# Two adaptively normalised transformer blocks, the second with a four-expert MLP

A Trainium2 kernel in raw Bass, and a series of changes to it. Each change is traced through the code, then its result is given.

Each of two layers normalises `X`, projects queries, keys and values, runs attention over 16 head pairs, and then adds a dense MLP (layer 0) or a four-expert MLP (layer 1). The attention is a software pipeline of halves numbered from -3: PE transposes the `qk` parts of a later pair, computes scores twice (once for the row maxima, once for the exponentials) and forms head outputs, while ACT exponentiates and copies banks out and Vector reduces maxima and scales results. Halves 4 to 11 run in a hardware loop and the rest are unrolled. PE, ACT and Vector share eight PSUM banks, with `TRB` (bank 7) serving the key, query and `oS` transposes. Each engine runs its own instruction stream, and only counted semaphore waits order them.

## The inputs

The reference program's inputs, by name, type and shape:

~~~text
x: float32 [2, 512, 144]
cond_1152: float32 [2, 144]
L0_cond_ln1_w: float32 [144]
L0_cond_ln1_b: float32 [144]
L0_cond_wq: float32 [144, 144]
L0_cond_wk: float32 [144, 144]
L0_cond_wv: float32 [144, 144]
L0_cond_wo: float32 [144, 144]
L0_cond_wo_b: float32 [144]
L0_cond_ln2_w: float32 [144]
L0_cond_ln2_b: float32 [144]
L0_cond_fc1_w: float32 [144, 576]
L0_cond_fc1_b: float32 [576]
L0_cond_fc2_w: float32 [576, 144]
L0_cond_fc2_b: float32 [144]
L0_cond_ada_w: float32 [144, 864]
L0_cond_ada_b: float32 [864]
L1_cond_w_adaln: float32 [144, 864]
L1_cond_b_adaln: float32 [864]
L1_cond_w_qkv: float32 [144, 432]
L1_cond_b_qkv: float32 [432]
L1_cond_w_proj: float32 [144, 144]
L1_cond_b_proj: float32 [144]
L1_cond_w_gate: float32 [144, 4]
L1_cond_w1: float32 [4, 144, 576]
L1_cond_b1: float32 [4, 576]
L1_cond_w2: float32 [4, 576, 144]
L1_cond_b2: float32 [4, 144]
~~~

## The kernel

This version passes the check below. Parts that the changes do not touch are left out, as marked.

~~~python
import concourse.bass as bass
from concourse import mybir
from contextlib import ExitStack
fp32 = mybir.dt.float32
bf16 = mybir.dt.bfloat16
ALU = mybir.AluOpType
ACT = mybir.ActivationFunctionType
AX = mybir.AxisListType
P = 128
B, S, D = 2, 512, 144
T = S // P
C = B * T
NH, HD = 16, 9
G4 = 4
NHG = NH // G4
NPAIR = B * NH // 2
DT = D - P
NPART = 6
TR_ = NPART * DT
TB_ = TR_ + 3
HID = 4 * D
E = 4
NM0 = -(-HID // P)
NM1 = E * HID // P
PW = 64
MXC = NPART * HD
NN = 2 * D + 2 * TR_
NG = 4 * D
NA = 4 * NN + NG
EPS = (1e-5, 1e-6)
Q_PART = ((0, 1, 2), (3, 4), (5,))
K_PART = ((0, 3, 5), (1, 4), (2,))
def two_blocks(nc, x, cond_t, consts, ada, rows, wqkv, w_tails, wo, w1, we_tails, w2, out):
    ctx = ExitStack()
    with ctx:
        def sb(name, shape, dt=fp32):
            return ctx.enter_context(nc.sbuf_tensor(name, shape, dt))
        def sem(name):
            return ctx.enter_context(nc.semaphore(name))
        A_PROB, A_KT, A_QT, A_QK = 0, 16384, 16384 + 8192, 16384 + 8192 + 4096
        arena = sb("arena", [P, A_QK + 8192])
        def f32(off, n):
            return arena[:, off:off + n]
        def b16(off, n):
            return arena[:, off:off + n].bitcast(bf16)
# ... lines 46 to 76 left out
        NW = 2 * 3 * D + HID + E
        w_src = f32(A_QT, NW)
        NS = NW - 3 * D
# ... lines 80 to 83 left out
        NE = E * HID
# ... lines 85 to 94 left out
        X = sb("X", [P, C, D])
# ... lines 96 to 107 left out
        NC_ = (P, 4, 4, 4, NM0 + NM1, E)
# ... lines 109 to 136 left out
        ps = ctx.enter_context(nc.psum_tensor("ps", [P, 8, 512], fp32))
        psb = [ps[:, n, :].bitcast(bf16) for n in range(8)]
        TRB, PVB = 7, 6
        NAMES = """x_in0 x_in1 cond_in consts_in ada1_in adat_in adag_in adar_in gb_in wo_in w2d_in wq_in wt_in
# ... lines 141 to 146 left out
        AT = """st ex sm mx nstep tq tk evq evk pv oev ot on vs spv spa spp qz""".split()
        a = [{n: sem(f"{n}{l}") for n in AT} for l in range(2)]
        block = ctx.enter_context(nc.Block())
        def pos(i, k):
            q, r = divmod(k, 4)
            hg = i + q
            return min(max(hg, 0), NHG - 1) if isinstance(i, int) else hg, r // 2, r % 2
        LOOP0, LOOPN = 4, 8
        def halves(eng, half, start):
            for h in range(start, LOOP0):
                half(0, h, True)
            with eng.Fori(0, LOOPN // 4) as i:
                for k in range(LOOP0, LOOP0 + 4):
                    half(i, k, False)
            for h in range(LOOP0 + LOOPN, NPAIR):
                half(0, h, True)
        def has(i, k, peeled, lo=0):
            return not peeled or lo <= 4 * i + k < NPAIR
        @block.sync
        def _(sp):
# ... lines 167 to 183 left out
            sp.dma_start(e_src[0:TR_, :], we_tails).then_inc(s["et_in"], 16)
            sp.wait_ge(a[1]["tq"], NPAIR)
            sp.dma_start(w1e, w1[0:P, HID:HID + NE]).then_inc(s["we_in"], 16)
            sp.dma_start(w2e, w2[HID:HID + NE, :].rearrange("(m p) d -> p m d", p=P)).then_inc(s["we_in"], 16)
# ... lines 188 to 198 left out
                def put(g):
                    return qk[:, kq, b, :, bass.ds(hg * G4, G4), g * HD:(g + 1) * HD]
                yield v4, r4, put, where
        @block.gpsimd
        def _(pool):
            def rstd(n, b):
                pool.wait_ge(s["ln_ve"], 2 * n + b + 1)
                pool.tensor_tensor(ln4[:, 1, b, :], ln4[:, 0, b, :], minus_half[:, :], ALU.pow).then_inc(s["ln_y"], 1)
# ... lines 207 to 233 left out
            def fold_fc2():
                pool.wait_ge(s["w2d_in"], 32)
                for b in range(B):
                    for m in range(NM0):
                        r = P if m < NM0 - 1 else HID - P * (NM0 - 1)
                        pool.tensor_tensor(w2g[0:r, b, m, :], w2g[0:r, 1, m, :], graw[0:r, 1, b, :], ALU.mult).then_inc(s["gated"], 1)
            def add_bias(n):
                for c in range(C):
                    pool.tensor_tensor(X[:, c, :], X[:, c, :], gbias[:, c // T, n, :], ALU.add).then_inc(s["xb"], 1)
            for l in range(2):
                q = a[l]
                def stage_v(i, u, first):
                    if not first:
                        pool.wait_ge(q["pv"], 8 * i + 4 * u - 4)
                    v = qkv[:, u * T:(u + 1) * T, bass.ds(2 * D + i * (G4 * HD), G4 * HD)]
                    pool.tensor_copy(vS[:, u, :, :, 1:1 + HD], v.rearrange("p t (h d) -> p t h d", h=G4)).then_inc(q["vs"], 1)
# ... lines 250 to 264 left out
                def round_of(i):
                    for u in range(B):
                        split_group(i, u, 2 * i + (u - 2))
                        stage_v(i - 1, u, False)
                for u in range(B):
                    pool.wait_ge(s["qkv_ev"], 8 * l + 4 * u + 4)
                    split_group(1, u, u)
                    stage_v(0, u, True)
# ... lines 273 to 295 left out
        def _(act):
# ... lines 297 to 301 left out
            def modulate(n, b):
                if n == 0:
                    act.wait_ge(s["mod_v"], 6)
                elif n == 1:
                    act.wait_ge(s["mod_v"], MODV)
                act.wait_ge(s["ln_zt"], 4 * n + 2 * b + 1)
                act.activation(hT[:, b, :], ps[:, b, :], ACT.Identity,
                               scale=ab_m[:, n // 2, n % 2, 0, b:b + 1],
                               bias=ab_m[:, n // 2, n % 2, 1, b:b + 1]).then_inc(s["ln_ht"], 1)
                act.wait_ge(s["ln_zt"], 4 * n + 2 * b + 2)
                for d in (t_a, t_h):
                    act.activation(d[0:TR_, b, :], ps[0:TR_, 2 + b, :], ACT.Identity,
                                   scale=ab_t[:, n // 2, n % 2, 0, b:b + 1],
                                   bias=ab_t[:, n // 2, n % 2, 1, b:b + 1]).then_inc(s["ln_tail"], 1)
            act.wait_ge(s["wt_in"], 16)
            act.activation(w_a[0:TR_, 0:3 * D], w_src[0:TR_, 0:3 * D], ACT.Copy).then_inc(s["wt_p"], 1)
            for l in range(2):
# ... lines 319 to 325 left out
                def copies(b, kq, where):
                    v4 = qkv[:, b * T:(b + 1) * T, kq * D:kq * D + G4 * HD].rearrange("p t (h d) -> p t h d", h=G4)
                    act.wait_ge(s["qkv_ev"], 8 * l + 4 * b + 4)
                    for g in where[0][1:]:
                        act.activation(qk[:, kq, b, :, 0:G4, g * HD:(g + 1) * HD], v4, ACT.Copy).then_inc(q["spa"], 1)
                    act.wait_ge(q["spv"], 8 * b + 4 * kq + 2)
                    g = where[1][1]
                    act.activation(qk[:, kq, b, :, 0:G4, g * HD:(g + 1) * HD],
                                   spl[:, kq].rearrange("p t (h d) -> p t h d", h=G4), ACT.Copy).then_inc(q["spa"], 1)
                def projected(lo, hi):
                    for c in range(lo, hi):
                        act.wait_ge(s["qkv_mm"], 8 * l + c + 1)
                        act.activation(qkv[:, c, :], ps[:, QKV_BANK[c], 0:3 * D], ACT.Copy).then_inc(s["qkv_ev"], 1)
                def outputs_out(g):
                    act.wait_ge(q["pv"], 4 * g + 4)
                    act.activation(oS[:, :], ps[:, PVB, :], ACT.Copy).then_inc(q["oev"], 1)
                def half(i, k, peeled):
                    hg, b, pp = pos(i, k)
                    for j in range(T):
                        if has(i, k, peeled):
                            if j == 0 and not (peeled and 4 * i + k < 4):
                                act.wait_ge(q["pv"], 8 * i + 2 * (k - pp) - 4)
                            act.wait_ge(q["st"], 16 * i + 4 * k + j + 1)
                            act.activation(prob[:, b, 2 * pp:2 * pp + 2, j, :], ps[:, 2 * (j % 2):2 * (j % 2) + 2, :],
                                           ACT.Exp, scale=1.0 / 3.0).then_inc(q["ex"], 1)
                        if j == 0 and k % 2 == 0 and (not peeled or 4 <= 4 * i + k):
                            outputs_out(2 * i + (k - 4) // 2)
                        if j == 0 and peeled and k == NPAIR - 1:
                            outputs_out(6)
                        if j == 0 and has(i, k + 3, peeled):
                            hg3, b3, p3 = pos(i, k + 3)
                            act.wait_ge(q["tk"], 4 * i + k + 4)
                            if l == 0 and peeled and k == -3:
                                act.wait_ge(s["kt_zero"], 2)
                                act.wait_ge(s["wt_v"], 4)
                            for hh in range(2):
                                act.activation(kT[64 * hh:64 * hh + 64, b3, bass.ds(4 * hg3 + 2 * p3 + hh, 1), :],
                                               psb[TRB][64 * hh:64 * hh + 64, 0:S].rearrange("p (a s) -> p a s", a=1),
                                               ACT.Copy).then_inc(q["evk"], 1)
                            act.activation(qT[:, b3, bass.ds(2 * hg3 + p3, 1), :],
                                           psb[TRB][:, S:2 * S].rearrange("p (a s) -> p a s", a=1),
                                           ACT.Copy).then_inc(q["evk"], 1)
                projected(0, T)
                copies(0, 0, Q_PART)
                copies(0, 1, K_PART)
                if l == 1:
                    modulate(2, 1)
                half(0, -3, True)
                half(0, -2, True)
                projected(T, C)
                copies(1, 0, Q_PART)
                copies(1, 1, K_PART)
                half(0, -1, True)
                if l == 0:
                    for n in range(3):
                        w = min(3, 8 - 3 * n) * D
                        act.wait_ge(s["gate_mm"], min(3 * n + 3, 8))
                        to = (we_tail[:, :].bitcast(fp32)[:, n * w:(n + 1) * w] if n < 2 else
                              g_last[:, :, :].rearrange("p b d -> p (b d)"))
                        act.activation(to, ps[:, GATE_BANK[n], 0:w], ACT.Copy).then_inc(s["gates_a"], 1)
                halves(act, half, 0)
                outputs_out(7)
                for b in range(B):
# ... lines 389 to 393 left out
                if l == 0:
                    for n in range(B * NM0):
                        b, m = divmod(n, NM0)
                        r = P if m < NM0 - 1 else HID - P * (NM0 - 1)
                        act.wait_ge(s["fc1_mm"], n + 1)
                        act.activation(hm0[0:r, b, m, :], ps[0:r, 4 + n % 4, :], ACT.Gelu, bias=b1c[0:r, m:m + 1]).then_inc(s["gelu"], 1)
                        if n == NM0 - 1:
                            modulate(1, 1)
                else:
                    for n in range(B * NM1):
                        b, m = divmod(n, NM1)
# ... lines 405 to 413 left out
        def _(v):
            def parts_of_weights(src, ta, tb, tc, dst, name, at, rows=TR_):
                v.tensor_copy(ta, src).then_inc(s[name], 1)
                v.wait_ge(s[name], at + 1)
                v.scalar_tensor_tensor(tb, ta, pick[0:rows, 2:3], src, ALU.mult, ALU.add).then_inc(s[name], 1)
                v.wait_ge(s[name], at + 2)
                v.tensor_copy(tc, tb).then_inc(s[name], 1)
                v.wait_ge(s[name], at + 3)
                v.scalar_tensor_tensor(dst, tc, pick[0:rows, 3:4], tb, ALU.mult, ALU.add).then_inc(s[name], 1)
# ... lines 423 to 433 left out
            def stats(n, b):
                for t in range(T):
                    if n == 0:
                        v.wait_ge(s[f"x_in{b}"], 16)
                    else:
                        v.wait_ge(s["x_new"], 8 * (n - 1) + b * T + t + 1)
                    v.bn_stats(st6[:, b, t, :], X[:, b * T + t, :]).then_inc(s["ln_stats"], 1)
                for t in range(T):
                    v.wait_ge(s["ln_stats"], 8 * n + 4 * b + t + 1)
                    v.bn_aggr(mv[:, b, t, :], st6[:, b, t, :]).then_inc(s["ln_aggr"], 1)
                v.wait_ge(s["ln_aggr"], 8 * n + 4 * b + 4)
                v.tensor_scalar(ln4[:, 0, b, :], mv[:, b, :, 1], EPS[n // 2], None, ALU.add).then_inc(s["ln_ve"], 1)
            def normalise(n, b):
                v.wait_ge(s["ln_y"], 2 * n + b + 1)
                for t in range(T):
                    v.tensor_scalar(z[:, b, t, 0:P], X[:, b * T + t, 0:P], mv[:, b, t, 0:1], ln4[:, 1, b, t:t + 1],
                                    ALU.subtract, ALU.mult).then_inc(s["ln_z"], 1)
                for t in range(T):
                    v.tensor_scalar(z[:, b, t, P:P + TR_].rearrange("p (g d) -> p g d", g=NPART),
                                    X[:, b * T + t, P:D].rearrange("p (g d) -> p g d", g=1).to_broadcast([P, NPART, DT]),
                                    mv[:, b, t, 0:1], ln4[:, 1, b, t:t + 1],
                                    ALU.subtract, ALU.mult).then_inc(s["ln_z"], 1)
            def tails(n, b):
                at = 6 * n + 3 * b
                v.wait_ge(s["ln_tail"], 4 * n + 2 * b + 2)
                v.scalar_tensor_tensor(t_b[0:TR_, b, :], t_a[0:TR_, b, :], pick[0:TR_, 0:1], t_h[0:TR_, b, :],
                                       ALU.mult, ALU.add).then_inc(s["ln_r"], 1)
                v.wait_ge(s["ln_r"], at + 1)
                v.tensor_copy(t_c[0:TR_, b, :], t_b[0:TR_, b, :]).then_inc(s["ln_r"], 1)
                v.wait_ge(s["ln_r"], at + 2)
                v.scalar_tensor_tensor(hR[0:TR_, b, :], t_c[0:TR_, b, :], pick[0:TR_, 1:2], t_b[0:TR_, b, :],
                                       ALU.mult, ALU.add).then_inc(s["ln_r"], 1)
            def modulation0(n, at):
                halves_ = ((sc1_m, ab_m, cm, 0, P), (sc1_t, ab_t, ct, 16, TR_))
                bank = 4 if n == 0 else 7
                for sc, ab, col, o, r in halves_:
                    v.tensor_scalar(sc[:, n, :], ps[0:r, bank, o + (2 * n + 1) * B:o + (2 * n + 2) * B], 1.0, None, ALU.add).then_inc(s["mod_v"], 1)
# ... lines 471 to 475 left out
            def modulation1():
                for ab, o, r in ((ab_m, 0, P), (ab_t, 16, TR_)):
                    cols = ps[0:r, 3, o + 4 * B:o + 8 * B].rearrange("p (n m b) -> p n m b", n=2, m=2)
                    v.tensor_scalar(ab[:, 1, :, 0, :], cols[:, :, 1, :], 1.0, None, ALU.add).then_inc(s["mod_v"], 1)
                    v.tensor_copy(ab[:, 1, :, 1, :], cols[:, :, 0, :]).then_inc(s["mod_v"], 1)
            def split_tails(at, lo, hi):
                cs, n = slice(lo, hi), hi - lo
                parts_of_weights(w_src[0:TB_, cs], w_a[0:TB_, 0:n], w_b[0:TB_, 0:n], w_c[0:TB_, 0:n], w_tail[0:TB_, cs], "wt_v", at, TB_)
# ... lines 484 to 500 left out
            for l in range(2):
                q = a[l]
                if l == 0:
                    tails(0, 0)
                    tails(0, 1)
                    v.wait_ge(s["mod_mm"], 2)
                    modulation0(1, 6)
# ... lines 508 to 513 left out
                    v.tensor_copy(cb_t[0:DT + 1], c_t[:, 4, :].rearrange("p (b o) -> p b o", o=1).to_broadcast([DT + 1, B, P])).then_inc(s["cb_v"], 1)
                def first_group(b):
                    v.wait_ge(s["qkv_ev"], 8 * l + 4 * b + 4)
                    for kq, where in ((0, Q_PART), (1, K_PART)):
                        at = 8 * b + 4 * kq
                        v4 = qkv[:, b * T:(b + 1) * T, kq * D:kq * D + G4 * HD].rearrange("p t (h d) -> p t h d", h=G4)
                        r4 = spl[:, kq].rearrange("p t (h d) -> p t h d", h=G4)
                        def put(g):
                            return qk[:, kq, b, :, 0:G4, g * HD:(g + 1) * HD]
                        v.tensor_copy(put(where[0][0]), v4).then_inc(q["spv"], 1)
                        v.wait_ge(q["spv"], at + 1)
                        if b == 1:
                            v.wait_ge(q["spa"], 3 * (kq + 1))
                        v.tensor_tensor(r4, v4, put(where[0][0]), ALU.subtract).then_inc(q["spv"], 1)
                        v.wait_ge(q["spv"], at + 2)
                        v.tensor_copy(put(where[1][0]), r4).then_inc(q["spv"], 1)
                        v.wait_ge(q["spv"], at + 3)
                        v.tensor_tensor(put(where[2][0]), r4, put(where[1][0]), ALU.subtract).then_inc(q["spv"], 1)
                def over_sum(g):
                    v.wait_ge(q["ot"], g + 1)
                    v.reciprocal(rc[:, :, :], ps[:, TRB, :].rearrange("p (t h c) -> p t h c", t=T, h=G4)[:, :, :, 0]).then_inc(q["on"], 1)
                def scaled(g, hg, b):
                    v.wait_ge(q["on"], 2 * g + 1)
                    v.tensor_tensor(o_tok[:, b * T:(b + 1) * T, bass.ds(hg * (G4 * HD), G4 * HD)].rearrange("p t (h d) -> p t h d", h=G4),
                                    ps[:, TRB, :].rearrange("p (t h c) -> p t h c", t=T, h=G4)[:, :, :, 1:1 + HD],
                                    rc[:, :, :].rearrange("p t (h o) -> p t h o", o=1).to_broadcast([P, T, G4, HD]),
                                    ALU.mult).then_inc(q["on"], 1)
                def half(i, k, peeled):
                    n4 = 4 * i + k
                    hg1, b1, p1 = pos(i, k + 1)
                    qm = qk[:, 0, b1, :, bass.ds(4 * hg1 + 2 * p1, 2), :]
                    m1 = mx[:, (k + 1) % 2]
                    do_q = has(i, k + 1, peeled)
                    at = 16 * i + 4 * (k + 1)
                    do_o = k % 2 == 1 and (not peeled or 5 <= n4 < NPAIR - 1)
                    if do_o:
                        over_sum(2 * i + (k - 5) // 2)
                    for n in range(8):
                        if has(i, k + 2, peeled):
                            v.wait_ge(q["sm"], 32 * i + 8 * (k + 2) + n + 1)
                            v.reduce_max(mx[:, k % 2, n // 2, n % 2:n % 2 + 1], ps[:, 4 + n % 2, :], AX.X).then_inc(q["mx"], 1)
                        if peeled and k == -1 and n == 3:
                            first_group(1)
                        if do_o and n == 0:
                            scaled(2 * i + (k - 5) // 2, *pos(i, k - 5)[0:2])
                        if do_q and n == 0:
                            v.wait_ge(q["mx"], 32 * i + 8 * (k + 1) + 8)
                            v.tensor_scalar(qm[:, :, :, MXC], m1, -1.0, None, ALU.mult).then_inc(q["nstep"], 1)
                        if do_q and n == 1:
                            v.wait_ge(q["nstep"], at + 1)
                            v.scalar_tensor_tensor(nmx[:, :, :], m1, -1.0, qm[:, :, :, MXC], ALU.mult, ALU.subtract).then_inc(q["nstep"], 1)
                        if do_q and n == 2:
                            v.wait_ge(q["nstep"], at + 2)
                            v.tensor_copy(qm[:, :, :, MXC + 1], nmx[:, :, :]).then_inc(q["nstep"], 1)
                        if do_q and n == 3:
                            v.wait_ge(q["nstep"], at + 3)
                            v.tensor_tensor(qm[:, :, :, MXC + 2], nmx[:, :, :], qm[:, :, :, MXC + 1], ALU.subtract).then_inc(q["nstep"], 1)
                        if do_q and n == 5:
                            v.wait_ge(q["tq"], n4 + 2)
                            v.tensor_copy(qT[:, b1, bass.ds(2 * hg1 + p1, 1), :],
                                          psb[TRB][:, 0:S].rearrange("p (a s) -> p a s", a=1)).then_inc(q["evq"], 1)
                    if peeled and n4 >= NPAIR - 2:
                        g = n4 - NPAIR + 7
                        over_sum(g)
                        scaled(g, g // 2, g % 2)
                first_group(0)
                if l == 1:
                    tails(2, 1)
                half(0, -3, True)
                half(0, -2, True)
                if l == 0:
                    v.wait_ge(s["mod_mm"], 3)
                    modulation1()
                def projected(b):
                    for c in range(b * T, (b + 1) * T):
                        v.wait_ge(s["proj_mm"], 8 * l + c + 1)
                        v.wait_ge(s["xb"], 16 * l + c + 1)
                        v.tensor_tensor(X[:, c, :], ps[:, 4 + 2 * b + c % 2, 0:D], X[:, c, :], ALU.add).then_inc(s["x_new"], 1)
                halves(v, half, -1)
                v.wait_ge(s["o_tr"], 4 * l + 2)
                v.tensor_copy(oTt[0:DT, 0, :], ps[0:DT, 2, :]).then_inc(s["oTt_ev"], 1)
                over_sum(7)
                scaled(7, 3, 1)
                n = 2 * l + 1
                projected(0)
                stats(n, 0)
                projected(1)
                normalise(n, 0)
                stats(n, 1)
                tails(n, 0)
                normalise(n, 1)
                if l == 1:
                    tails(3, 1)
                else:
                    def expert_tails(lo, hi):
                        for e in range(lo, hi):
                            cs = slice(e * HID, (e + 1) * HID)
                            if e:
                                v.wait_ge(s["et_v"], 4 * e)
                            parts_of_weights(e_src[0:TR_, cs], e_a[0:TR_], e_b[0:TR_], e_c[0:TR_], we_tail[0:TR_, cs], "et_v", 4 * e)
                    def mlp_out(b):
                        for c in range(b * T, (b + 1) * T):
                            v.wait_ge(s["fc2_mm"], c + 1)
                            v.wait_ge(s["xb"], 8 + c + 1)
                            v.tensor_tensor(X[:, c, :], ps[:, b + 2 * (c % 2), 0:D], X[:, c, :], ALU.add).then_inc(s["x_new"], 1)
                    v.wait_ge(s["et_in"], 16)
                    v.wait_ge(s["gated"], GATED)
                    expert_tails(0, 3)
                    tails(1, 1)
                    mlp_out(0)
                    stats(2, 0)
                    expert_tails(3, E)
                    normalise(2, 0)
                    tails(2, 0)
                    mlp_out(1)
                    stats(2, 1)
                    normalise(2, 1)
            v.memset(below[:, :, :], 0.0).then_inc(s["bias2"], 1)
# ... lines 632 to 642 left out
            def chain(ins):
                nonlocal r
                ins.then_inc(s["moe_acc"], 1)
                r += 1
                v.wait_ge(s["moe_acc"], r)
# ... lines 648 to 664 left out
            for e in range(E):
                for c in range(C):
                    if e == 0:
                        v.tensor_scalar(acc[:, c, :], b2_row[:, 0, :], cw[:, c, 0:1], None, ALU.mult).then_inc(s["bias2"], 1)
                    else:
                        v.wait_ge(s["bias2"], E + (e - 1) * C + c + 1)
                        v.scalar_tensor_tensor(acc[:, c, :], b2_row[:, e, :], cw[:, c, e:e + 1], acc[:, c, :],
# ... lines 672 to 686 left out
        def _(pe):
            mm = nc.tensor.matmul
            def columns(l, n):
                bank = (4, 7, 3, 3)[2 * l + n]
                o = 0 if (l, n) == (0, 0) else NG + (2 * l + n) * NN
                for m in range(2):
                    at = (4 * l + 2 * n + m) * B
                    cs = slice(o + m * D, o + m * D + P)
                    mm(ps[:, bank, at:at + B], ada_m[:, cs], c_m[:, 4, :], start=True, stop=False)
                    mm(ps[:, bank, at:at + B], ada_t[0:DT + 1, cs], c_t[:, 4, :], start=False, stop=True)
                for m in range(2):
                    at = 16 + (4 * l + 2 * n + m) * B
                    cs = slice(o + 2 * D + m * TR_, o + 2 * D + (m + 1) * TR_)
                    mm(ps[0:TR_, bank, at:at + B], ada_m[:, cs], c_m[:, 4, :], start=True, stop=False)
                    last = mm(ps[0:TR_, bank, at:at + B], ada_t[0:DT + 1, cs], c_t[:, 4, :], start=False, stop=True)
                return last
            pe.wait_ge(s["ada1_in"], 16)
            pe.wait_ge(s["adat_in"], 16)
            pe.wait_ge(s["silu_v"], 6)
            columns(0, 0).then_inc(s["mod_mm"], 1)
            def gate_rows(lo, hi):
                pe.wait_ge(s["cb_v"], 2)
                pe.wait_ge(s["adag_in"], 16)
                for n in range(lo, hi):
                    g, b = divmod(n, B)
                    if n >= 6:
                        pe.wait_ge(s["qkv_ev"], C)
                    cs = slice(NN + g * D, NN + (g + 1) * D)
                    to = ps[:, GATE_BANK[n // 3], (n % 3) * D:(n % 3 + 1) * D]
                    mm(to, cb_m[:, b, :], ada_m[:, cs], start=True, stop=False)
                    last = mm(to, cb_t[0:DT + 1, b, :], ada_t[0:DT + 1, cs], start=False, stop=True)
                last.then_inc(s["gate_mm"], hi - lo)
            def transpose_z(n, b):
                pe.wait_ge(s["ln_z"], 16 * n + 8 * b + 4)
                if n == 0:
                    pe.wait_ge(s["consts_in"], 16)
# ... lines 723 to 729 left out
            def normed(n, b):
                pe.wait_ge(s["ln_ht"], 2 * n + b + 1)
                pe.wait_ge(s["ln_r"], 3 * (2 * n + b + 1))
            for l in range(2):
                q = a[l]
                if l == 0:
# ... lines 736 to 741 left out
                    pe.wait_ge(s["mod_v"], 6)
                else:
                    pe.wait_ge(s["gelu"], B * NM0)
                    pe.wait_ge(s["ones_h"], 1)
                def project(lo, hi):
                    kr = TB_ if l else TR_
                    for c in range(lo, hi):
                        b, t = divmod(c, T)
                        normed(2 * l, b)
                        if l == 0 and c == 3:
                            pe.wait_ge(s["mod_v"], 12)
                        if c >= T:
                            pe.wait_ge(s["qkv_ev"], 8 * l + max(4, c - 1))
                        to = ps[:, QKV_BANK[c], 0:3 * D]
                        mm(to, hT[:, b, t * P:(t + 1) * P], wq_m[:, l, :], start=True, stop=False)
                        mm(to, hR[0:kr, b, t * P:(t + 1) * P],
                           w_tail[0:kr, 3 * D * l:3 * D * (l + 1)], start=False, stop=True).then_inc(s["qkv_mm"], 1)
                project(0, T)
                if l == 0:
                    normed(0, 1)
                    columns(1, 0)
                    columns(1, 1).then_inc(s["mod_mm"], 1)
                else:
                    transpose_z(2, 1)
                def ready_kq(i, k, peeled):
                    n3 = 4 * i + k + 3
                    if not has(i, k + 3, peeled):
                        return
                    if not (peeled and n3 == 0):
                        pe.wait_ge(q["evk"], 12 * i + 3 * (k + 3))
                    if not (peeled and n3 < 2):
                        pe.wait_ge(q["evq"], 1 if peeled and n3 == 2 else 4 * i + k + 1)
                    if k % 2 == 1 and (not peeled or n3 >= 8):
                        pe.wait_ge(q["on"], 4 * i + 2 * ((k - 3) // 2))
                    if peeled and n3 < 4:
                        b3 = n3 // 2
                        pe.wait_ge(q["spv"], 8 * b3 + 8)
                        pe.wait_ge(q["spa"], 6 * b3 + 6)
                        if l == 1:
                            pe.wait_ge(q["qz"], 1)
                        else:
                            pe.wait_ge(s["qk_pad"], 2)
                        pe.wait_ge(s["qkv_ev"], 8 * l + 4 * b3 + 4)
                        pe.wait_ge(s["id_b"], 1)
                    else:
                        pe.wait_ge(q["spp"], 14 * (2 * i + (k + 3) // 2 - 1))
                def ready_max(i, k, peeled):
                    if not has(i, k + 1, peeled):
                        return
                    pe.wait_ge(q["nstep"], 16 * i + 4 * (k + 1) + 4)
                    if peeled and k % 2 == 1 and k + 3 >= NPAIR:
                        pe.wait_ge(q["on"], 2 * ((k - 3) // 2))
                    n = 12 * i + 3 * (k + 4)
                    pe.wait_ge(q["evk"], (6 if k == -1 else min(n, 3 * NPAIR)) if peeled else n)
                def outputs_to_tokens(g):
                    last_ = isinstance(g, int) and g >= 5
                    pe.wait_ge(q["evq"], NPAIR if last_ else 2 * g + 6)
                    if last_:
                        pe.wait_ge(q["on"], 2 * g)
                    pe.wait_ge(q["oev"], g + 1)
                    for t in range(T):
                        last = pe.transpose(ps[:, TRB, t * P:(t + 1) * P], oS[:, t * P:(t + 1) * P], idf[:, :])
                    last.then_inc(q["ot"], 1)
                def head_outputs(m, g, u):
                    c, h0 = m // 2, (m % 2) * (S // 2)
                    if m == 0:
                        pe.wait_ge(q["vs"], g + 1)
                        if isinstance(g, int):
                            if l == 0:
                                pe.wait_ge(s["vs_pad"], 2)
                        if not (isinstance(g, int) and g == 0):
                            pe.wait_ge(q["oev"], g)
                    if m % 2 == 0:
                        pe.wait_ge(q["ex"], 8 * g + 5 + c)
                    for h in range(G4):
                        last = mm(ps[32 * h:32 * h + 32, PVB, h0:h0 + S // 2], vS[:, u, c, h, :],
                                  prob[:, u, h, c, h0:h0 + S // 2], start=(m == 0), stop=(c == T - 1),
                                  tile_position=(0, 32 * h), skip_group_check=True)
                    if m % 2:
                        last.then_inc(q["pv"], 1)
                def half(i, k, peeled):
# ... lines 823 to 825 left out
                    hg2, b2, p2 = pos(i, k + 2)
                    hg3, b3, p3 = pos(i, k + 3)
                    odd = k % 2 == 1
                    def score_for_max(j, hh):
                        n = 2 * j + hh
                        if not (peeled and n4 == -2 and n < 2):
                            pe.wait_ge(q["mx"], 32 * i + 8 * (k + 2) + n - 1)
                        mm(ps[:, 4 + hh, :], qT[:, b2, bass.ds(2 * hg2 + p2, 1), j * P:(j + 1) * P],
                           kT[:, b2, bass.ds(4 * hg2 + 2 * p2 + hh, 1), :], start=True, stop=True).then_inc(q["sm"], 1)
                    kq_at = 3 if peeled and k == -1 else 0
                    def transposes_kq():
                        if has(i, k + 3, peeled):
                            if not has(i, k + 2, peeled):
                                ready_kq(i, k, peeled)
                            for w, kq in ((0, 1), (1, 0)):
                                for t in range(T):
                                    last = pe.transpose(psb[TRB][:, w * S + t * P:w * S + (t + 1) * P],
                                                        qk[:, kq, b3, t, bass.ds(4 * hg3 + 2 * p3, 2), :], idb[:, :])
                            last.then_inc(q["tk"], 1)
                    for j in range(T):
                        if has(i, k + 2, peeled):
                            if j == 0:
                                pe.wait_ge(q["evk"], 12 * i + 3 * (k + 3))
                            score_for_max(j, 0)
                        if has(i, k, peeled):
                            if j == 0:
                                pe.wait_ge(q["evq"], n4 + 1)
                                if l == 0 and peeled and k == 0:
                                    pe.wait_ge(s["gates_a"], 3)
                                    pe.wait_ge(s["mod_v"], MODV)
                            if not (peeled and n4 == 0 and j < 2):
                                pe.wait_ge(q["ex"], 16 * i + 4 * k + j - 1)
                            for hh in range(2):
                                last = mm(ps[:, 2 * (j % 2) + hh, :],
                                          kT[:, b, bass.ds(4 * hg + 2 * pp + hh, 1), j * P:(j + 1) * P],
                                          qT[:, b, bass.ds(2 * hg + pp, 1), :], start=True, stop=True)
                            last.then_inc(q["st"], 1)
                        if l == 0 and peeled and k in (-2, -1):
                            gate_rows(4 * (k + 2) + j, 4 * (k + 2) + j + 1)
                        if peeled and k == -2 and j:
                            project(*((4, 6), (6, 7), (7, 8))[j - 1])
                        if has(i, k + 2, peeled):
                            if j == kq_at:
                                ready_kq(i, k, peeled)
                            if j == 2:
                                ready_max(i, k, peeled)
                            score_for_max(j, 1)
                        if peeled and k >= NPAIR - 2:
                            if j == 3 and k == NPAIR - 2:
                                outputs_to_tokens(5)
                            if j == 2 and k == NPAIR - 1:
                                outputs_to_tokens(6)
                            for m in LAST_PIECES[k - NPAIR + 2][j]:
                                head_outputs(m, k - NPAIR + 8, k % 2)
                        elif 4 * odd + j and (not peeled or n4 >= 2 + odd):
                            sl = 4 * odd + j
                            g = 2 * i + (k - 2 - odd) // 2
                            u = ((k - 2 - odd) // 2) % 2
                            for m in ((6, 7) if sl == 7 else (sl - 1,)):
                                head_outputs(m, g, u)
                        if j == kq_at:
                            transposes_kq()
                        if j == 2 and has(i, k + 1, peeled):
                            if not has(i, k + 2, peeled):
                                ready_max(i, k, peeled)
                            for t in range(T):
                                last = pe.transpose(psb[TRB][:, t * P:(t + 1) * P],
                                                    qk[:, 0, b1, t, bass.ds(4 * hg1 + 2 * p1, 2), :], idb[:, :])
                            last.then_inc(q["tq"], 1)
                        if j == 3 and not odd and (not peeled or 4 <= n4 < NPAIR - 2):
                            outputs_to_tokens(2 * i + (k - 4) // 2)
                def transpose_heads(b):
                    if b == 0:
                        pe.wait_ge(q["ex"], 4 * NPAIR)
                    pe.wait_ge(q["on"], 14 + 2 * b)
                    for t in range(T):
# ... lines 902 to 906 left out
                def project_heads(b):
                    pe.wait_ge(s["oT_ev"], 2 * l + b + 1)
                    pe.wait_ge(s["oTt_ev"], 2 * l + b + 1)
                    for c in range(b * T, (b + 1) * T):
# ... lines 911 to 913 left out
                        to = ps[:, 4 + 2 * b + c % 2, 0:D]
                        mm(to, oT[:, b, t * P:(t + 1) * P], wog_m[:, b, l, :], start=True, stop=False)
                        mm(to, oTt[0:DT, b, t * P:(t + 1) * P], wog_t[:, b, l, :],
                           start=False, stop=True).then_inc(s["proj_mm"], 1)
                half(0, -3, True)
                halves(pe, half, -2)
                head_outputs(6, 7, 1)
                head_outputs(7, 7, 1)
# ... lines 922 to 928 left out
                if l == 0:
                    pe.wait_ge(s["w1d_in"], 16)
                    pe.wait_ge(s["wt_v"], 4)
                    def mlp_up(b):
# ... lines 933 to 935 left out
                        for m in range(NM0):
                            n = b * NM0 + m
                            r = P if m < NM0 - 1 else HID - P * (NM0 - 1)
                            if n >= 4:
                                pe.wait_ge(s["gelu"], n - 3)
                            mm(ps[0:r, 4 + n % 4, :], w1d[:, m * P:m * P + r], hT[:, b, :], start=True, stop=False)
                            mm(ps[0:r, 4 + n % 4, :], w_tail[0:TR_, 6 * D + m * P:6 * D + m * P + r], hR[0:TR_, b, :],
                               start=False, stop=True).then_inc(s["fc1_mm"], 1)
                    def mlp_down(b):
                        pe.wait_ge(s["gated"], GATED)
                        normed(1, b)
                        for c in range(b * T, (b + 1) * T):
# ... lines 948 to 950 left out
                            for m in range(NM0):
                                r = P if m < NM0 - 1 else HID - P * (NM0 - 1)
                                if t == 0:
                                    pe.wait_ge(s["gelu"], NM0 * b + m + 1)
# ... lines 955 to 962 left out
                    mlp_down(1)
                else:
                    pe.wait_ge(s["we_in"], 48)
                    pe.wait_ge(s["et_v"], 4 * E)
                    pe.wait_ge(s["x_new"], 24)
                    def up(b, lo, hi):
                        for m in range(lo, hi):
                            n = b * NM1 + m
                            normed(3, b)
                            if n >= 4:
                                pe.wait_ge(s["gelu"], B * NM0 + n - 3)
                            mm(ps[:, 4 + n % 4, :], w1e[:, m * P:(m + 1) * P], hT[:, b, :], start=True, stop=False)
                            mm(ps[:, 4 + n % 4, :], we_tail[0:TR_, m * P:(m + 1) * P], hR[0:TR_, b, :],
                               start=False, stop=True).then_inc(s["fc1_mm"], 1)
                    def gate_logits():
                        for c in range(C):
                            b, t = divmod(c, T)
                            mm(ps[:, 0, c * E:(c + 1) * E], hT[:, b, t * P:(t + 1) * P], gate_m[:, :], start=True, stop=False)
                            last = mm(ps[:, 0, c * E:(c + 1) * E], hR[0:TR_, b, t * P:(t + 1) * P],
                                      w_tail[0:TR_, 6 * D + HID:NW], start=False, stop=True)
                        last.then_inc(s["lg_mm"], 1)
# ... lines 984 to 1010 left out
GATED = 8 + 6 + 2 * NM0
UP0 = 2
QKV_BANK = (4, 5, 6, 7, 6, 1, 6, 1)
GATE_BANK = (0, 2, 1)
LAST_PIECES = (((), (0, 1), (2, 3, 4), (5, 6, 7)), ((), (0, 1), (2, 3), (4, 5)))
MODV = 16
ROUTE = 1 + 3 * E + 7
_INS = ["x", "cond_t", "consts", "ada", "rows", "wqkv", "w_tails", "wo", "w1", "we_tails", "w2"]
def _lay_out(i):
# ... lines 1020 to 1022 left out
    def tail(w):
        return np.tile(w[P:D], (NPART, 1))
# ... lines 1025 to 1028 left out
    for w in ada:
        for lo in (0, 3):
            norms += [w[:, lo * D:(lo + 2) * D]] + [np.tile(w[:, m * D + P:(m + 1) * D], (1, NPART)) for m in (lo, lo + 1)]
# ... lines 1032 to 1065 left out
def kernel(**inputs):
# ... lines 1067 to 1073 left out
    for name in _INS:
        arr = _np.ascontiguousarray(laid[name])
        arrays[f"in_{name}"] = arr
        args.append(nc.dram_tensor(f"in_{name}", arr.shape, _mybir.dt.from_np(arr.dtype), kind="ExternalInput").ap())
    args.append(nc.dram_tensor("out_0", (B * S, D), _mybir.dt.float32, kind="ExternalOutput").ap())
# ... lines 1079 to 1082 left out
~~~

## The check

Each version is built for the chip and then run in the instruction-level simulator with its race detector on. The run must end, and the outputs must be finite and agree with the reference within bounds. A version can fail by a data race (a PSUM bank conflict among them), a semaphore race, a deadlock, NaN or inf, wrong values, a read of memory that it has not written, or a refusal by the build. The simulator fills memory that was never written with NaN and refuses most reads of bytes that still belong to an earlier tile.

## Change 1, to the kernel above

~~~diff
--- before.py
+++ after.py
@@ -577,10 +577,9 @@
                         over_sum(g)
                         scaled(g, g // 2, g % 2)
                 first_group(0)
-                if l == 1:
-                    tails(2, 1)
                 half(0, -3, True)
                 half(0, -2, True)
+                first_group(1)
                 if l == 0:
                     v.wait_ge(s["mod_mm"], 3)
                     modulation1()
@@ -602,9 +601,8 @@
                 stats(n, 1)
                 tails(n, 0)
                 normalise(n, 1)
-                if l == 1:
-                    tails(3, 1)
-                else:
+                tails(n, 1)
+                if l == 0:
                     def expert_tails(lo, hi):
                         for e in range(lo, hi):
                             cs = slice(e * HID, (e + 1) * HID)
~~~

The change adds a first_group(1) call after half(0, -2), leaves the one inside half, drops tails(2, 1), and runs tails(n, 1) after normalise(n, 1) in both layers. Two things are to be checked: whether each spv count that first_group(1) waits on stands for the write it needs, and whether hR[:, 1, :] holds the second layer's first norm when project reads it.

Each pass over `kq` in `first_group(b)` sets `at = 8 * b + 4 * kq` and adds four to `spv`. `first_group(0)` brings 8, and the added `first_group(1)` brings 16, each of its waits falling on its own writes. `half(0, -1, True)` then calls `first_group(1)` again at `n == 3`. Its `tensor_copy` rewrites query part 0 in `qk`, but the wait for 9 passes at once, since `spv` stands at 16, and `spa` passed 3 long ago. The subtract reads that part unordered after the copy. The Trainium skill's page "VectorE: DVE Perf Modes" says that the drain between two such Vector instructions does not make the read safe without a semaphore. The rewritten bytes equal the old ones, so a stale read here returns the same values; the check still counts a data race.

`normed(2, 1)` waits for `ln_r` at 18, three per `tails` call. The calls are now (0, 0), (0, 1), (1, 0), (1, 1), (1, 1) again after `expert_tails(0, 3)`, and (2, 0): 18 without `tails(2, 1)`. `project` would read norm 1's `hR[:, 1, :]`, a second fault. Layer 0's half -1 comes earlier and is met first.

Verdict: it fails with a data race.

Result: the version failed with a data race.

~~~text
RaceCondition: Single-core race (core 0)
READ(arena) without proper synchronization with prior op WRITE(arena) which is DVE instruction #105, but this READ is only synchronized with DVE instructions through #101.
Prior Instruction I-1953 : DVE TensorCopy wait:S[qkv_ev]>=8 out=[dt.bfloat16@arena_set+61440:[[73728, 128], [1024, 4], [64, 4], [1, 9]]] in=[dt.float32@qkv_set+1728:[[3456, 128], [432, 4], [1, 36]]]  update:S[spv0]++1
Current Instruction I-1956 : DVE TensorTensor wait:S[spa0]>=3 out=[dt.float32@spl_set:[[288, 128], [1, 144]]] in=[dt.float32@qkv_set+1728:[[3456, 128], [432, 4], [1, 36]], dt.bfloat16@arena_set+61440:[[73728, 128], [1024, 4], [64, 4], [1, 9]]] op=AluOpType.subtract  update:S[spv0]++1
~~~

## Change 2, to the kernel above

~~~diff
--- before.py
+++ after.py
@@ -368,9 +368,9 @@
                 projected(0, T)
                 copies(0, 0, Q_PART)
                 copies(0, 1, K_PART)
+                half(0, -3, True)
                 if l == 1:
                     modulate(2, 1)
-                half(0, -3, True)
                 half(0, -2, True)
                 projected(T, C)
                 copies(1, 0, Q_PART)
@@ -552,8 +552,8 @@
                         if has(i, k + 2, peeled):
                             v.wait_ge(q["sm"], 32 * i + 8 * (k + 2) + n + 1)
                             v.reduce_max(mx[:, k % 2, n // 2, n % 2:n % 2 + 1], ps[:, 4 + n % 2, :], AX.X).then_inc(q["mx"], 1)
-                        if peeled and k == -1 and n == 3:
-                            first_group(1)
+                        if l == 1 and peeled and k == -2 and n == 3:
+                            tails(2, 1)
                         if do_o and n == 0:
                             scaled(2 * i + (k - 5) // 2, *pos(i, k - 5)[0:2])
                         if do_q and n == 0:
@@ -577,10 +577,9 @@
                         over_sum(g)
                         scaled(g, g // 2, g % 2)
                 first_group(0)
-                if l == 1:
-                    tails(2, 1)
                 half(0, -3, True)
                 half(0, -2, True)
+                first_group(1)
                 if l == 0:
                     v.wait_ge(s["mod_mm"], 3)
                     modulation1()
@@ -602,9 +601,8 @@
                 stats(n, 1)
                 tails(n, 0)
                 normalise(n, 1)
-                if l == 1:
-                    tails(3, 1)
-                else:
+                tails(n, 1)
+                if l == 0:
                     def expert_tails(lo, hi):
                         for e in range(lo, hi):
                             cs = slice(e * HID, (e + 1) * HID)
@@ -619,7 +617,6 @@
                     v.wait_ge(s["et_in"], 16)
                     v.wait_ge(s["gated"], GATED)
                     expert_tails(0, 3)
-                    tails(1, 1)
                     mlp_out(0)
                     stats(2, 0)
                     expert_tails(3, E)
@@ -709,8 +706,6 @@
                 pe.wait_ge(s["adag_in"], 16)
                 for n in range(lo, hi):
                     g, b = divmod(n, B)
-                    if n >= 6:
-                        pe.wait_ge(s["qkv_ev"], C)
                     cs = slice(NN + g * D, NN + (g + 1) * D)
                     to = ps[:, GATE_BANK[n // 3], (n % 3) * D:(n % 3 + 1) * D]
                     mm(to, cb_m[:, b, :], ada_m[:, cs], start=True, stop=False)
@@ -769,8 +764,8 @@
                         return
                     if not (peeled and n3 == 0):
                         pe.wait_ge(q["evk"], 12 * i + 3 * (k + 3))
-                    if not (peeled and n3 < 2):
-                        pe.wait_ge(q["evq"], 1 if peeled and n3 == 2 else 4 * i + k + 1)
+                    if not (peeled and n3 < 3):
+                        pe.wait_ge(q["evq"], 4 * i + k + 1)
                     if k % 2 == 1 and (not peeled or n3 >= 8):
                         pe.wait_ge(q["on"], 4 * i + 2 * ((k - 3) // 2))
                     if peeled and n3 < 4:
@@ -791,8 +786,7 @@
                     pe.wait_ge(q["nstep"], 16 * i + 4 * (k + 1) + 4)
                     if peeled and k % 2 == 1 and k + 3 >= NPAIR:
                         pe.wait_ge(q["on"], 2 * ((k - 3) // 2))
-                    n = 12 * i + 3 * (k + 4)
-                    pe.wait_ge(q["evk"], (6 if k == -1 else min(n, 3 * NPAIR)) if peeled else n)
+                    pe.wait_ge(q["evk"], min(12 * i + 3 * (k + 4), 3 * NPAIR) if peeled else 12 * i + 3 * (k + 4))
                 def outputs_to_tokens(g):
                     last_ = isinstance(g, int) and g >= 5
                     pe.wait_ge(q["evq"], NPAIR if last_ else 2 * g + 6)
@@ -856,16 +850,20 @@
                             if not (peeled and n4 == 0 and j < 2):
                                 pe.wait_ge(q["ex"], 16 * i + 4 * k + j - 1)
                             for hh in range(2):
+                                if j == 0 and hh == 1 and not odd:
+                                    ready_kq(i, k, peeled)
                                 last = mm(ps[:, 2 * (j % 2) + hh, :],
                                           kT[:, b, bass.ds(4 * hg + 2 * pp + hh, 1), j * P:(j + 1) * P],
                                           qT[:, b, bass.ds(2 * hg + pp, 1), :], start=True, stop=True)
                             last.then_inc(q["st"], 1)
+                        if j == 0 and not odd:
+                            transposes_kq()
                         if l == 0 and peeled and k in (-2, -1):
                             gate_rows(4 * (k + 2) + j, 4 * (k + 2) + j + 1)
-                        if peeled and k == -2 and j:
-                            project(*((4, 6), (6, 7), (7, 8))[j - 1])
+                        if peeled and k == -2 and j >= 2:
+                            project(2 * j, 2 * j + 2)
                         if has(i, k + 2, peeled):
-                            if j == kq_at:
+                            if j == 0 and odd:
                                 ready_kq(i, k, peeled)
                             if j == 2:
                                 ready_max(i, k, peeled)
@@ -883,7 +881,7 @@
                             u = ((k - 2 - odd) // 2) % 2
                             for m in ((6, 7) if sl == 7 else (sl - 1,)):
                                 head_outputs(m, g, u)
-                        if j == kq_at:
+                        if j == 0 and odd:
                             transposes_kq()
                         if j == 2 and has(i, k + 1, peeled):
                             if not has(i, k + 2, peeled):
~~~

The change calls transposes_kq at j == 0 of every half, moves modulate(2, 1), tails and first_group(1), regroups the later projections, and alters several waits. Two things are to be checked: whether gate_rows writes bank 1 only after ACT has copied the projections out, and whether transposes_kq in half(0, -2) finds qk complete and TRB free.

`QKV_BANK` puts tiles 5 and 7 in bank 1, and `GATE_BANK[2]` is 1 too, for gate rows 6 and 7. Those rows are issued in half(0, -1) at j = 2 and 3. At j = 0 of that half `if j == 0 and odd:` runs `ready_kq(0, -1)`, with n3 = 2 and b3 = 1, which waits for `qkv_ev` at 8, all of layer 0's copies. Bank 1 is free before row 6.

In half(0, -2) `has(0, -2)` is false and `has(0, 0)` true, so no `ready_kq` runs there. Its transposes take pair 1, heads 2 and 3 of batch 0. In half(0, -3) `has(0, -1)` is false, so `transposes_kq` ran `ready_kq`, waiting for `spv` at 8 and `spa` at 6: every part of batch 0's first four heads. `TRB` last held pair 0, and ACT's three copies of it bring `evk` to 3, which PE awaits ahead of `score_for_max(0, 0)`. Vector's first `TRB` read in the pipeline needs `tq`, first raised in half(0, -1) at j == 2, behind that half's own `transposes_kq` and a wait for `evk` at 9.

`tails(2, 1)` follows the fourth `reduce_max`, whose score precedes `project(4, 6)`, so `ln_r` reaches 18 without a circle.

Verdict: it passes the check.

Result: the version passed the check.

## Change 3, to the kernel above

~~~diff
--- before.py
+++ after.py
@@ -769,8 +769,8 @@
                         return
                     if not (peeled and n3 == 0):
                         pe.wait_ge(q["evk"], 12 * i + 3 * (k + 3))
-                    if not (peeled and n3 < 2):
-                        pe.wait_ge(q["evq"], 1 if peeled and n3 == 2 else 4 * i + k + 1)
+                    if not (peeled and n3 < 3):
+                        pe.wait_ge(q["evq"], 4 * i + k + 1)
                     if k % 2 == 1 and (not peeled or n3 >= 8):
                         pe.wait_ge(q["on"], 4 * i + 2 * ((k - 3) // 2))
                     if peeled and n3 < 4:
~~~

The change drops the wait on evq from ready_kq for the third head pair and leaves the count for later pairs as it was. Two things are to be checked: whether the evq counts of later pairs still cover every reuse of TRB, and whether Vector's copy from psb[TRB] into qT is complete before transposes_kq in half(0, -1) overwrites that bank.

`ready_kq` asks later pairs for `evq` at `4 * i + k + 1`, which is n3 - 2. Vector raises `evq` once per pair, and PE issues the query transposes of pair k + 1 at j == 2 of half k. For n3 of 3 and more `kq_at` is 0, so the transposes of pair n3 come at j == 0 of half n3 - 3, when pairs 0 to n3 - 3 have gone through `TRB` for Vector. Those are n3 - 2 copies, and the count covers them.

In half(0, -1), where n3 is 2, `kq_at` is 3. At j == 2 PE puts pair 0 into `psb[TRB][:, 0:S]`; at j == 3 `transposes_kq` writes the same columns. Vector makes its copy at n == 5, after the `reduce_max` that raises `mx` to 14. PE's last wait on Vector before the write is in `score_for_max(3, 1)`, for `mx` at 8 + 7 - 1 = 14. That count stands for the reduction directly ahead of the copy, not for the copy.

PE can therefore write bank 7 while Vector reads it. The Trainium skill's page "PSUM — Partial Sum Buffer" describes this as a bank collision that corrupts the read.

Verdict: it fails with a data race.

Result: the version failed with a data race.

~~~text
PsumBankConflict: PSUM bank conflict (core 0): PE WRITE(ps) and the earlier DVE READ(ps) both use PSUM bank 7, partitions 0-31, and nothing orders them: the earlier instruction is DVE instruction #108 and engine PE is only synchronized with DVE instructions through #107. Two engines may not access one 2048-byte PSUM bank within the same 32-partition quadrant at the same time, reads included and whether or not their bytes overlap (here partitions 0-127 on DVE and 0-127 on PE): the bank is one single-ported RAM per partition and the hardware does not arbitrate. On trn2 the NEFF runs to completion and NRT reports TRAINIUM_NC_ERROR_TYPE_PSUM_COLLISION (NRT_EXEC_COMPLETED_WITH_ERR, code 1004), a colliding read can return corrupted data and a colliding Activation or DVE write is mostly dropped; measured for every pairing of a PE write, an Activation read or write and a DVE read or write in one block, clean across quadrants and across banks. Order the two with a semaphore wait, or put them on different banks. (neuron-cc's scheduler fences such pairs, in a pass concourse does not run; Tile serializes the accesses to each PSUM bank.)
[cut]
~~~

## Change 4, on top of change 2

~~~diff
--- before.py
+++ after.py
@@ -368,9 +368,9 @@
                 projected(0, T)
                 copies(0, 0, Q_PART)
                 copies(0, 1, K_PART)
-                half(0, -3, True)
                 if l == 1:
                     modulate(2, 1)
+                half(0, -3, True)
                 half(0, -2, True)
                 projected(T, C)
                 copies(1, 0, Q_PART)
@@ -706,6 +706,8 @@
                 pe.wait_ge(s["adag_in"], 16)
                 for n in range(lo, hi):
                     g, b = divmod(n, B)
+                    if n >= 6:
+                        pe.wait_ge(s["qkv_ev"], C)
                     cs = slice(NN + g * D, NN + (g + 1) * D)
                     to = ps[:, GATE_BANK[n // 3], (n % 3) * D:(n % 3 + 1) * D]
                     mm(to, cb_m[:, b, :], ada_m[:, cs], start=True, stop=False)
@@ -826,10 +828,9 @@
                             pe.wait_ge(q["mx"], 32 * i + 8 * (k + 2) + n - 1)
                         mm(ps[:, 4 + hh, :], qT[:, b2, bass.ds(2 * hg2 + p2, 1), j * P:(j + 1) * P],
                            kT[:, b2, bass.ds(4 * hg2 + 2 * p2 + hh, 1), :], start=True, stop=True).then_inc(q["sm"], 1)
-                    kq_at = 3 if peeled and k == -1 else 0
                     def transposes_kq():
                         if has(i, k + 3, peeled):
-                            if not has(i, k + 2, peeled):
+                            if not has(i, k + 2 * odd, peeled):
                                 ready_kq(i, k, peeled)
                             for w, kq in ((0, 1), (1, 0)):
                                 for t in range(T):
~~~

The change puts modulate(2, 1) ahead of half(0, -3), restores the qkv_ev wait in gate_rows, removes kq_at, and makes transposes_kq test has(i, k + 2 * odd). Two things are to be checked: whether every transposes_kq has the waits of ready_kq ahead of it, and whether modulate(2, 1) needs nothing that depends on ACT's later half(0, -3).

`transposes_kq` calls `ready_kq` itself when `has(i, k + 2 * odd, peeled)` is false. In an odd half this tests pair k + 2: where it exists, `if j == 0 and odd:` has already called `ready_kq`, and at k = -3 the inner call runs. In an even half it tests pair k: where it exists, the call between the two score matmuls stands ahead, and at k = -2 the inner call waits for `evk` 3, `spv` 8 and `spa` 6. Halves 13 to 15 transpose no keys, because pair k + 3 does not exist. Both sites that once read `kq_at` test `j == 0` and `odd` in the version it starts from, so nothing reads it now.

`modulate(2, 1)` waits for `ln_zt` at 11 and 12 only. ACT's half(0, -3) waits for `tk` at 1 and raises `evk`. PE issues `transpose_z(2, 1)` before its `half(0, -3, True)`, and matmuls complete in program order by the Trainium skill's page "TensorE: Matmul & The Clock Gate", so those transposes finish before `tk` moves. No circle forms.

The restored `qkv_ev` wait for C repeats a count that `ready_kq(0, -1)` awaits at j = 0.

Verdict: it passes the check.

Result: the version passed the check.

## Change 5, on top of change 4

~~~diff
--- before.py
+++ after.py
@@ -368,9 +368,9 @@
                 projected(0, T)
                 copies(0, 0, Q_PART)
                 copies(0, 1, K_PART)
+                half(0, -3, True)
                 if l == 1:
                     modulate(2, 1)
-                half(0, -3, True)
                 half(0, -2, True)
                 projected(T, C)
                 copies(1, 0, Q_PART)
@@ -706,8 +706,6 @@
                 pe.wait_ge(s["adag_in"], 16)
                 for n in range(lo, hi):
                     g, b = divmod(n, B)
-                    if n >= 6:
-                        pe.wait_ge(s["qkv_ev"], C)
                     cs = slice(NN + g * D, NN + (g + 1) * D)
                     to = ps[:, GATE_BANK[n // 3], (n % 3) * D:(n % 3 + 1) * D]
                     mm(to, cb_m[:, b, :], ada_m[:, cs], start=True, stop=False)
@@ -851,8 +849,6 @@
                             if not (peeled and n4 == 0 and j < 2):
                                 pe.wait_ge(q["ex"], 16 * i + 4 * k + j - 1)
                             for hh in range(2):
-                                if j == 0 and hh == 1 and not odd:
-                                    ready_kq(i, k, peeled)
                                 last = mm(ps[:, 2 * (j % 2) + hh, :],
                                           kT[:, b, bass.ds(4 * hg + 2 * pp + hh, 1), j * P:(j + 1) * P],
                                           qT[:, b, bass.ds(2 * hg + pp, 1), :], start=True, stop=True)
~~~

The change removes the ready_kq call between the two score matmuls of even halves, removes the qkv_ev wait from gate_rows, and puts modulate(2, 1) after half(0, -3). Two things are to be checked: whether earlier waits on evk, evq and spp cover transposes_kq in every even half, and whether bank 1 has been copied into qkv before gate_rows writes it.

For even k from 0 up `has(i, k, peeled)` is true, so `transposes_kq` calls no `ready_kq`; at k = -2 it still does. At j == 0 PE waits for `evk` at `12 * i + 3 * (k + 3)` before `score_for_max(0, 0)`, and for `evq` at `n4 + 1`, which is 4i + k + 1, before the scores. Both are the counts that `ready_kq` names. For `spp`, an even k has (k + 3) // 2 equal to (k + 2) // 2, so the odd half before it awaited the same count: 14 for halves 1 and 2, 28 for 3 and 4, and 84 for the loop's last half and 12. Half 0 takes pair 3, whose `spv` 16 and `spa` 12 half(0, -1) awaited for pair 2. The `on` wait belongs to odd halves, which keep `ready_kq`.

Gate rows 6 and 7 go to bank 1 at j = 2 and 3 of half(0, -1). At j = 0 there `ready_kq(0, -1)` waits for `qkv_ev` at 8, so tiles 5 and 7 have left that bank.

In layer 1 ACT's half(0, -3) needs only `tk` at 1, and `project(4, 6)` waits on `ln_ht` at 6 for the later `modulate(2, 1)`.

Verdict: it passes the check.

Result: the version passed the check.

## Change 6, to the kernel above

~~~diff
--- before.py
+++ after.py
@@ -856,6 +856,8 @@
                             if not (peeled and n4 == 0 and j < 2):
                                 pe.wait_ge(q["ex"], 16 * i + 4 * k + j - 1)
                             for hh in range(2):
+                                if j == 0 and hh == 1 and not odd:
+                                    ready_kq(i, k, peeled)
                                 last = mm(ps[:, 2 * (j % 2) + hh, :],
                                           kT[:, b, bass.ds(4 * hg + 2 * pp + hh, 1), j * P:(j + 1) * P],
                                           qT[:, b, bass.ds(2 * hg + pp, 1), :], start=True, stop=True)
~~~

The change adds a ready_kq call in even halves between the two score matmuls of j == 0, and keeps the later call. Two things are to be checked: whether every count that ready_kq waits for can be reached before this half's first st increment, and whether both matmuls still write their ps banks only after ACT has read the earlier scores.

`last.then_inc(q["st"], 1)` hangs on the second score matmul, so the added `ready_kq` stands ahead of the half's first `st`. At the same j PE has already waited for `evk` at `12 * i + 3 * (k + 3)` in front of `score_for_max(0, 0)` and for `evq` at `n4 + 1` in front of the scores, the very counts `ready_kq` names. Its `on` wait applies to odd k only. For `spp`, 2i + (k + 3) // 2 is the same in an even half as in the preceding odd half, whose own `ready_kq` awaited that count. At k = 0, `spv` 16, `spa` 12 and `qkv_ev` were awaited in half(0, -1), also with b3 = 1. At k = 14 pair 17 does not exist and the call returns. Every count has been reached already, so ACT's `ex` cannot be starved.

The `ex` wait for 16i + 4k - 1 stands before `for hh in range(2):`. That count is ACT's read at j == 2 of the preceding half, a single activation over banks 0 and 1. Both matmuls write those banks behind it, and at pair 0 in layer 0 `gates_a` at 3 guards them. A wait between two separate banks moves neither write earlier.

Verdict: it passes the check.

Result: the version passed the check.
